# A change to a kernel

A Trainium2 kernel in raw Bass for eight cores. Each change is traced through the code before it is run; then its result is given, and at the end why.

## The inputs

From the reference program:

~~~python
kernel_name = 'mk_recurrent_d1_jaxref_1024_d7847b'
def setup_inputs(seed: int = 0):
    np.random.seed(seed)
    _w = jnp.asarray
    def _L0_attn_setup():
        import jax, jax.numpy as jnp
        import numpy as np
        D_MODEL, D_STATE, EXPAND = (1024, 64, 2)
        D_INNER = EXPAND * D_MODEL
        BATCH, SEQ = (4, 2048)
        def _scan_recurrence(a, b):
            def combine(e1, e2):
                a1, b1 = e1
                a2, b2 = e2
                return (a1 * a2, a2 * b1 + b2)
            _, h = jax.lax.associative_scan(combine, (a, b), axis=1)
            return h
        key = jax.random.key(seed)
        ks = jax.random.split(key, 7)
        s = lambda *d: 1.0 / np.sqrt(d[0])
        x = jax.random.normal(ks[0], (BATCH, SEQ, D_MODEL), dtype=jnp.float32)
        W_in = jax.random.normal(ks[1], (D_MODEL, 2 * D_INNER), dtype=jnp.float32) * s(D_MODEL)
        W_xp = jax.random.normal(ks[2], (D_INNER, 2 * D_STATE + 1), dtype=jnp.float32) * s(D_INNER)
        W_B = jax.random.normal(ks[3], (D_STATE, D_INNER), dtype=jnp.float32) * s(D_STATE)
        W_C = jax.random.normal(ks[4], (D_STATE, D_INNER), dtype=jnp.float32) * s(D_STATE)
        W_out = jax.random.normal(ks[5], (D_INNER, D_MODEL), dtype=jnp.float32) * s(D_INNER)
        D = jnp.ones((D_INNER,), dtype=jnp.float32)
        A_log = jnp.asarray(np.log(0.01), dtype=jnp.float32)
        return {'x': x, 'W_in': W_in, 'W_xp': W_xp, 'W_B': W_B, 'W_C': W_C, 'W_out': W_out, 'D': D, 'A_log': A_log}
    _L0_attn_in = _L0_attn_setup()
    def _L0_ffn_setup():
        import jax, jax.numpy as jnp
        import numpy as np
        TOP_K = 2
        key = jax.random.key(seed)
        ks = jax.random.split(key, 7)
        B_, S, D, F, E, R = (2, 2048, 1024, 4096, 4, 4)
        x = jax.random.normal(ks[0], (B_, S, D), dtype=jnp.float32)
        Wg = jax.random.normal(ks[1], (E, D), dtype=jnp.float32) * (1.0 / np.sqrt(D))
        bg = jnp.zeros((E,), dtype=jnp.float32)
        Wi = jax.random.normal(ks[2], (F, D), dtype=jnp.float32) * (1.0 / np.sqrt(D))
        Wo = jax.random.normal(ks[3], (D, F), dtype=jnp.float32) * (1.0 / np.sqrt(F))
        A = jax.random.normal(ks[4], (E, R, D), dtype=jnp.float32) * (1.0 / np.sqrt(D))
        Bm = jax.random.normal(ks[5], (E, F, R), dtype=jnp.float32) * 0.01
        return {'x': x, 'Wg': Wg, 'bg': bg, 'Wi': Wi, 'Wo': Wo, 'A': A, 'B': Bm}
    _L0_ffn_in = _L0_ffn_setup()
    _d = {
        "L0_attn_x": _L0_attn_in["x"],
        "L0_attn_W_in": _L0_attn_in["W_in"],
        "L0_attn_W_xp": _L0_attn_in["W_xp"],
        "L0_attn_W_B": _L0_attn_in["W_B"],
        "L0_attn_W_C": _L0_attn_in["W_C"],
        "L0_attn_W_out": _L0_attn_in["W_out"],
        "L0_attn_D": _L0_attn_in["D"],
        "L0_attn_A_log": _L0_attn_in["A_log"],
        "L0_ffn_Wg": _L0_ffn_in["Wg"],
        "L0_ffn_bg": _L0_ffn_in["bg"],
        "L0_ffn_Wi": _L0_ffn_in["Wi"],
        "L0_ffn_Wo": _L0_ffn_in["Wo"],
        "L0_ffn_A": _L0_ffn_in["A"],
        "L0_ffn_B": _L0_ffn_in["B"],
    }
    _x0 = _d["L0_attn_x"]
    _d["L0_attn_x"] = jax.random.normal(jax.random.fold_in(jax.random.key(seed), 1), (8, 4096, 1024), dtype=_x0.dtype)
    del _x0
    return _d
~~~

## The kernel

This version passes the check below. Parts that the changes do not touch are left out, as marked.

~~~python
import contextlib
import numpy as np
import ml_dtypes
import concourse.bass as bass
import concourse.mybir as mybir
from concourse.bass_utils import run_bass_kernel_spmd
F32 = mybir.dt.float32
BF16 = mybir.dt.bfloat16
AF = mybir.ActivationFunctionType
ALU = mybir.AluOpType
AX = mybir.AxisListType
S = 4096
DM = 1024
DI = 2048
DS = 64
FF = 4096
NE = 4
KC = DM // 128
MC = DI // 128
T = 512
NT = S // T
NB = T // 128
NG = 8
SET_EXP_LN = 6
SET_SILU = 18
AT_L2 = 4
AT_TR = (12, 20)
AT_LOW = 25
AT_GATE = 29
AT_SPREAD = 10
AT_FOLD = 12
AT_BC0 = 12
def build_program():
    nc = bass.Bass("TRN2", target_bir_lowering=False, dynamic_dma_scratch_size=8192)
    bfnp = ml_dtypes.bfloat16
    def din(name, shape):
        return nc.dram_tensor(name, shape, F32, kind="ExternalInput").ap()
    x_d = din("x", [S, DM])
    wi_d = din("wi", [NG * 2, 128, KC * 256])
    wo_d = din("wo", [16, 128, 4 * 512])
    win_d = din("w_in", [MC, 128, 2 * KC * 128])
    wout_d = din("w_out", [4, 128, 4 * DM])
    wbc_d = din("w_bc", [128, DI])
    wint_d = din("w_int", [KC, 128, MC * 128])
    wxp_d = din("w_xp", [128, MC * 129])
    apad_d = din("a_pad", [128, KC * 128])
    bstk_d = din("b_stk", [128, NG * 128])
    bg_d = din("bg", [128, NE])
    dcol_d = din("dcol", [128, MC])
    alog_d = din("a_log", [128, 1])
    out_d = nc.dram_tensor("out", [S, DM], F32, kind="ExternalOutput").ap()
    xnT_d = nc.dram_tensor("xnT", [NT, 128, KC * T], BF16, kind="Internal").ap()
    g_d = nc.dram_tensor("g", [S, DM], BF16, kind="Internal").ap()
    idb_d = nc.inline_tensor(np.eye(128, dtype=bfnp), name="c_idb").ap()
    sel = np.zeros((128, NE), np.float32)
    sel[16:16 + NE] = np.eye(NE)
    sel_d = nc.inline_tensor(sel, name="c_sel").ap()
    rank_d = nc.inline_tensor(np.tile(np.arange(NE, 0, -1, dtype=np.float32), (128, NB)), name="c_rank").ap()
    def load_act_set(e, setid):
        e.add_instruction(mybir.InstLoadActFuncSet(
            name=nc.get_next_instruction_name(), act_func_set_id=setid, ins=[], outs=[]))
    es = contextlib.ExitStack()
    with es:
        def sem(name):
            return es.enter_context(nc.semaphore(name))
        idb = es.enter_context(nc.sbuf_tensor("idb", [128, 128], BF16))
        selt = es.enter_context(nc.sbuf_tensor("selt", [128, NE], F32))
        rank = es.enter_context(nc.sbuf_tensor("rank", [128, NB * NE], F32))
        bgr = es.enter_context(nc.sbuf_tensor("bgr", [128, NE], F32))
        dcol = es.enter_context(nc.sbuf_tensor("dcol_s", [128, MC], F32))
        alog = es.enter_context(nc.sbuf_tensor("alog", [128, 1], F32))
        nacol = es.enter_context(nc.sbuf_tensor("nacol", [128, 1], F32))
        epsc = es.enter_context(nc.sbuf_tensor("epsc", [128, 1], F32))
        hcar = es.enter_context(nc.sbuf_tensor("hcar", [128, MC], F32))
        stat = [es.enter_context(nc.sbuf_tensor(f"stat{i}", [128, 12], F32)) for i in range(2)]
        mv = es.enter_context(nc.sbuf_tensor("mv", [128, 2 * NB], F32))
        lnv = es.enter_context(nc.sbuf_tensor("lnv", [128, NB], F32))
        rstd = es.enter_context(nc.sbuf_tensor("rstd", [128, NB], F32))
        def small(name, n):
            return es.enter_context(nc.sbuf_tensor(name, [128, n], F32))
# ... lines 81 to 84 left out
        arena = es.enter_context(nc.sbuf_tensor("arena", [128, 219168], mybir.dt.uint8))
        base = nc.sbuf_base - 219168
        top = [base]
        def region(n):
            at = top[0]
            top[0] += n
            return at
        def at(name, n, dt, addr):
            return nc.alloc_sbuf_tensor_at(name, [128, n], dt, offset=addr)
        r_wi, r_wo0, r_wo1, r_h = region(65536), region(32768), region(32768), region(32768)
        r_xnt, r_x, r_xn, r_mx = region(8192), region(8192), region(4128), region(4096)
        r_r1, r_v2, r_g = region(4096), region(4096), region(4096)
        r_ba, r_low, r_l, r_w, r_ex = region(4096), region(2048), region(2048), region(2048), region(8192)
        assert top[0] - base <= 219168, top[0] - base
        Wi = at("Wi", 32768, BF16, r_wi)
        Wo = at("Wo", 32768, BF16, r_wo0)
        h = at("h", FF // 128 * T, BF16, r_h)
        xnT = at("xnT_s", KC * T, BF16, r_xnt)
        xb = [at(f"xb{i}", DM, F32, r_x + 4096 * i) for i in range(2)]
        xh = [at(f"xh{i}", DM, F32, r_h + 4096 * i) for i in range(NB)]
        xnb = [at(f"xnb{i}", DM, BF16, r_xn + 2048 * i) for i in range(2)]
        m1x, mdx, w1x, w2x = (at(n, NB * 128, BF16, r_mx + 1024 * i)
                              for i, n in enumerate(("m1x", "mdx", "w1x", "w2x")))
        r1 = [at(f"r1_{i}", 1024, BF16, r_r1 + 2048 * i) for i in range(2)]
        v2 = [at(f"v2_{i}", 1024, BF16, r_v2 + 2048 * i) for i in range(2)]
        gout = at("gout", NB * 512, BF16, r_g)
        Bstk = at("Bstk", NG * 128, BF16, r_ba)
        Apad = at("Apad", KC * 128, BF16, r_ba + 2048)
        lowsb = at("lowsb", T, F32, r_low)
        L1 = at("L1", T, BF16, r_l)
        LD = at("LD", T, BF16, r_l + 1024)
# ... lines 116 to 120 left out
        WproD = at("WproD", KC * 128, BF16, r_mx + 2048)
        W_in = at("W_in", 32768, BF16, r_wi)
        W_out = at("W_out", 16384, BF16, r_wo0)
        ybf = [at(f"ybf{i}", MC * T, BF16, r_wo1 + 16384 * i) for i in range(2)]
# ... lines 125 to 128 left out
        szs = [at(f"szs{i}", T, BF16, r_h + 28672 + 1024 * i) for i in range(4)]
        xo = [at(f"xo{i}", DM, F32, a) for i, a in enumerate((r_x, r_x + 4096, r_mx, r_xnt))]
        bx = [at(f"bx{i}", T, F32, r_r1 + 2048 * i) for i in range(2)]
        hb = [at(f"hb{i}", T, F32, r_v2 + 2048 * i) for i in range(2)]
        t1 = [at(f"t1_{i}", T, F32, r_g + 2048 * i) for i in range(2)]
        WBC = at("WBC", DI, BF16, r_ba)
        arep = [at("arep0", T, F32, r_low), at("arep1", T, F32, r_l)]
        bcr = [at(f"bcr{i}", T, BF16, r_w + 1024 * i) for i in range(2)]
        rl = at("rl", T, F32, r_ex)
        la = at("la", T, F32, r_ex + 2048)
        gi = [at(f"gi{i}", DM, BF16, a) for i, a in enumerate((r_ex + 4096, r_ex + 6144, r_xnt + 4096, r_xnt + 6144))]
        tmp = [at("tmp0", T, F32, r_xn), at("tmp1", T, F32, r_xn + 2048)]
        PS = es.enter_context(nc.psum_tensor("ps", [128, 4096], F32))
        def bank(i):
            return PS[:, 512 * i:512 * (i + 1)]
# ... lines 144 to 150 left out
        s_x = [sem("s_x0"), sem("s_x1")]
        s_eps = sem("s_eps")
        s_zero = sem("s_zero")
        s_st = sem("s_st")
        s_mv = sem("s_mv")
        s_ln = sem("s_ln")
        s_rs = sem("s_rs")
        s_xn = sem("s_xn")
        s_tr = sem("s_tr")
        s_xt = sem("s_xt")
        s_xst = sem("s_xst")
        s_low = sem("s_low")
        s_lsb = sem("s_lsb")
        s_gt = sem("s_gt")
        s_gc = sem("s_gc")
        s_dif = sem("s_dif")
        s_m2 = sem("s_m2")
        s_ex = sem("s_ex")
        s_mx = sem("s_mx")
# ... lines 170 to 172 left out
        s_tile = sem("s_tile")
        s_upq = sem("s_upq")
        s_r1 = sem("s_r1")
        s_v1 = sem("s_v1")
# ... lines 177 to 208 left out
        s_gi = [sem(f"s_gi{i}") for i in range(4)]
        s_os = [sem(f"s_os{i}") for i in range(4)]
        def place(m):
            return m % 2 if m < NB * NT - 2 else m - (NB * NT - 2) + 2
        with nc.Block() as blk:
            @blk.sync
            def _(sp):
                def load_x(n):
                    sp.dma_start(out=xb[n % 2][:], in_=x_d[n * 128:(n + 1) * 128, :]).then_inc(s_x[n % 2], 16)
                for n in range(NB):
                    sp.dma_start(out=xh[n][:], in_=x_d[n * 128:(n + 1) * 128, :]).then_inc(s_xh[n], 16)
                sp.dma_start(out=idb[:], in_=idb_d).then_inc(s_id, 16)
                for dst, src in ((selt, sel_d), (rank, rank_d), (bgr, bg_d), (dcol, dcol_d), (alog, alog_d)):
                    sp.dma_start(out=dst[:], in_=src).then_inc(s_cst, 16)
                for t in range(NT):
                    sp.wait_ge(s_xt, NB * (t + 1))
                    sp.dma_start(out=xnT_d[t], in_=xnT[:]).then_inc(s_xst, 16)
                    if t + 1 < NT:
                        for b in range(NB):
                            n = NB * (t + 1) + b
                            if n - 2 >= NB:
                                sp.wait_ge(s_xn, n - 1)
                            load_x(n)
                    if t == NT - 1:
                        sp.wait_ge(s_xst, 16 * NT)
                        sp.wait_ge(s_upq, NG * NT)
                        sp.dma_start(out=xnTB[0][:], in_=xnT_d[0]).then_inc(s_xl[0], 16)
                    for half in range(2):
                        sp.wait_ge(s_g, 8 * t + 4 * half + 4)
                        sp.dma_start(out=g_d[t * T:(t + 1) * T, half * 512:(half + 1) * 512]
                                     .rearrange("(b p) d -> p b d", p=128),
                                     in_=gout.rearrange("p (b d) -> p b d", d=512)).then_inc(s_gst, 16)
                def load_xg(m):
                    i = place(m)
                    sp.dma_start(out=xo[i][:], in_=x_d[m * 128:(m + 1) * 128, :]).then_inc(s_xo[i], 16)
                    sp.dma_start(out=gi[i][:], in_=g_d[m * 128:(m + 1) * 128, :]).then_inc(s_gi[i], 16)
                def store(m):
                    i = place(m)
                    sp.wait_ge(s_ox, 2 * m + 2)
                    sp.dma_start(out=out_d[m * 128:(m + 1) * 128, :], in_=xo[i][:]).then_inc(s_os[i], 16)
                sp.wait_ge(s_gst, 16 * 2 * NT)
                sp.wait_ge(s_dn, 8 * NT)
                sp.dma_start(out=xnTB[1][:], in_=xnT_d[1]).then_inc(s_xl[1], 16)
                sp.wait_ge(s_fold, KC)
                load_xg(0)
                load_xg(1)
                for t in range(1, NT):
                    if t + 1 < NT:
                        sp.wait_ge(s_xz, 2 * MC * t)
                        sp.dma_start(out=xnTB[(t + 1) % 2][:], in_=xnT_d[t + 1]).then_inc(s_xl[(t + 1) % 2], 16)
                    for b in range(NB):
                        m = NB * (t - 1) + b
                        store(m)
                        sp.wait_ge(s_os[m % 2], 16 * (m // 2 + 1))
                        load_xg(m + 2)
                    if t == NT - 1:
                        sp.wait_ge(s_xz, 2 * MC * t)
                        sp.wait_ge(s_dlm, NT)
                        load_xg(NB * NT - 2)
                        load_xg(NB * NT - 1)
                for m in range(NB * (NT - 1), NB * NT):
                    store(m)
                sp.wait_ge(s_os[0], 16 * (NB * NT // 2 - 1))
                sp.wait_ge(s_os[1], 16 * (NB * NT // 2 - 1))
                sp.wait_ge(s_os[2], 16)
                sp.wait_ge(s_os[3], 16)
            @blk.gpsimd
            def _(pool):
                def load_wi(i):
                    pool.dma_start(out=Wi[:, i * 2048:(i + 1) * 2048], in_=wi_d[i]).then_inc(s_wi[i], 16)
                for n in range(NB - 1):
                    pool.wait_ge(s_xh[n], 16)
                pool.dma_start(out=Apad[:], in_=apad_d).then_inc(s_ap, 16)
                load_wi(0)
                load_wi(1)
                pool.dma_start(out=Bstk[:], in_=bstk_d).then_inc(s_bst, 16)
                for i in range(2, 16):
                    load_wi(i)
                for i in range(16):
                    pool.dma_start(out=Wo[:, i * 2048:(i + 1) * 2048], in_=wo_d[i]).then_inc(s_wo[i], 16)
                def load_wint(kc):
                    pool.dma_start(out=winT[kc % 2][:], in_=wint_d[kc]).then_inc(s_wit[kc % 2], 16)
                pool.wait_ge(s_tr, NB * NT)
                pool.dma_start(out=Wxp[:], in_=wxp_d).then_inc(s_wxp, 16)
                pool.wait_ge(s_xn, NB * NT)
                load_wint(0)
                load_wint(1)
                for mc in range(MC):
                    if mc % 2 == 0:
                        pool.wait_ge(s_upq, NG * (NT - 1) + mc // 2 + 1)
                    if mc == MC - 2:
                        pool.wait_ge(s_xl[0], 16)
                    pool.dma_start(out=W_in[:, mc * 2048:(mc + 1) * 2048], in_=win_d[mc]).then_inc(s_wi[mc], 16)
                pool.wait_ge(s_tile, 9 * NT)
                pool.dma_start(out=WBC[:], in_=wbc_d).then_inc(s_wbc, 16)
                for kc in range(2, KC):
                    pool.wait_ge(s_fold, kc - 1)
                    load_wint(kc)
                pool.wait_ge(s_dn, 8 * (NT - 1) + 4)
                for i in range(4):
                    pool.dma_start(out=W_out[:, i * 4096:(i + 1) * 4096], in_=wout_d[i]).then_inc(s_wo[i], 16)
                def softplus(t):
                    pool.wait_ge(s_dl, 4 * t + 4)
                    pool.tensor_tensor(rl[:], rl[:], la[:], op=ALU.add).then_inc(s_spl, 1)
                softplus(0)
                for t in range(NT):
                    for mc in range(MC):
                        n = MC * t + mc
                        if t + 1 < NT:
                            pool.wait_ge(s_hs, n + 1)
                            pool.tensor_copy(hcar[:, mc:mc + 1], hb[n % 2][:, T - 1:T]).then_inc(s_hc, 1)
                        if mc == 9 and t + 1 < NT:
                            softplus(t + 1)
            @blk.tensor
            def _(pe):
                def transposes(n, bk):
                    pe.wait_ge(s_xn, n + 1)
                    pb = bank(bk).bitcast(BF16)
                    for kc in range(KC):
                        mm = pe.transpose(pb[:, kc * 128:(kc + 1) * 128], xnb[n % 2][:, kc * 128:(kc + 1) * 128],
                                          idb[:])
                    mm.then_inc(s_tr, 1)
                def low(t, bk):
                    pe.wait_ge(s_xt, NB * (t + 1))
                    for kc in range(KC):
                        mm = pe.matmul(bank(bk), Apad[:, kc * 128:(kc + 1) * 128], xnT[:, kc * T:(kc + 1) * T],
                                       start=(kc == 0), stop=(kc == KC - 1))
                    mm.then_inc(s_low, 1)
                def gates(t, bk):
                    pe.wait_ge(s_lsb, t + 1)
                    for b in range(NB):
                        mm = pe.matmul(bank(bk)[:, b * NE:(b + 1) * NE], lowsb[:, b * 128:(b + 1) * 128], selt[:],
                                       start=True, stop=True)
                    mm.then_inc(s_gt, 1)
                def spread(t, bks):
                    pe.wait_ge(s_mx, 10 * (t + 1))
                    for src, bk in zip((m1x, mdx, w1x, w2x), bks):
                        for b in range(NB):
                            mm = pe.matmul(bank(bk)[:, b * 128:(b + 1) * 128], src[:, b * 128:(b + 1) * 128], idb[:],
                                           start=True, stop=True)
                        mm.then_inc(s_sp, 1)
                def rank_pass(g, src, opens):
                    for q in range(4):
                        mm = pe.matmul(bank(4 * (g % 2) + q), Bstk[32 * q:32 * q + 32, g * 128:(g + 1) * 128],
                                       src[32 * q:32 * q + 32, :], start=(q in opens), stop=(q not in opens),
                                       tile_position=(32 * q, 0), skip_group_check=True)
                    return mm
                def base(t, g, q, opens):
                    if t == 0 and q % 2 == 0:
                        pe.wait_ge(s_wi[2 * g + q // 2], 16)
                    for kc in range(KC):
                        c = (2 * g + q // 2) * 2048 + kc * 256 + (q % 2) * 128
                        mm = pe.matmul(bank(4 * (g % 2) + q), Wi[:, c:c + 128], xnT[:, kc * T:(kc + 1) * T],
                                       start=(opens and kc == 0), stop=(kc == KC - 1), skip_group_check=True)
                    return mm
                def section(t, g):
                    if g > 0:
                        pe.wait_ge(s_r1, 16 * t + 2 * g)
                        mm = rank_pass(g - 1, LD, ())
                    if g < NG:
                        mm = rank_pass(g, L1, () if t == 0 and g == 0 else (2, 3))
                    mm.then_inc(s_tile, 1)
                def up(t):
                    for g in range(NG):
# ... lines 373 to 386 left out
                        if t == 0 and g == 0:
                            base(t, g, 2, True)
                            base(t, g, 3, True).then_inc(s_upq, 1)
                            spread(0, (4, 5, 6, 7))
                            pe.wait_ge(s_l, 2)
                            pe.wait_ge(s_bst, 16)
                            section(t, g)
                        else:
                            section(t, g)
                            base(t, g, 2, False)
                            base(t, g, 3, False).then_inc(s_upq, 1)
                def fold(kc):
                    if kc == 0:
                        pe.wait_ge(s_wxp, 16)
                    pe.wait_ge(s_wit[kc % 2], 16 * (kc // 2 + 1))
                    if kc >= 4:
                        pe.wait_ge(s_fcp, 2 * (kc - 3))
                    for i in range(MC):
                        mm = pe.matmul(bank(4 + kc % 4)[:, 0:129], winT[kc % 2][:, i * 128:(i + 1) * 128],
                                       Wxp[:, i * 129:(i + 1) * 129], start=(i == 0), stop=(i == MC - 1))
                    mm.then_inc(s_fold, 1)
                def raw_bc(t):
                    pe.wait_ge(s_xl[t % 2], 16 * (t // 2 + 1))
                    for kc in range(KC):
                        mm = pe.matmul(bank(0), WproBC[:, kc * 128:(kc + 1) * 128], xnTB[t % 2][:, kc * T:(kc + 1) * T],
                                       start=(kc == 0), stop=(kc == KC - 1))
                    mm.then_inc(s_bcm, 1)
                    for kc in range(KC):
                        mm = pe.matmul(bank(1), WproD[:, kc * 128:(kc + 1) * 128], xnTB[t % 2][:, kc * T:(kc + 1) * T],
                                       start=(kc == 0), stop=(kc == KC - 1))
                    mm.then_inc(s_dlm, 1)
                def down(t):
                    last = t == NT - 1
                    for half in range(2):
                        if half == 0:
                            pe.wait_ge(s_v2, 16 * t + 14)
                        else:
                            if last:
                                pe.wait_ge(s_fcp, 2 * KC)
                            else:
                                pe.wait_ge(s_lsb, t + 2)
                                pe.wait_ge(s_gc, 15 * (t + 1) + 1)
                        for fc in range(32):
                            if half == 0:
                                if fc == AT_L2:
                                    section(t, NG)
                                if not last:
                                    if fc == AT_TR[0]:
                                        pe.wait_ge(s_v2, 16 * t + 16)
                                        transposes(NB * (t + 1), 4)
                                        transposes(NB * (t + 1) + 1, 5)
                                    if fc == AT_TR[1]:
                                        transposes(NB * (t + 1) + 2, 6)
                                        transposes(NB * (t + 1) + 3, 7)
                                    if fc == AT_LOW:
                                        low(t + 1, 4)
                                    if fc == AT_GATE:
                                        gates(t + 1, 5)
                                elif fc >= AT_FOLD and fc % 2 == 0 and (fc - AT_FOLD) // 2 < KC:
                                    if fc == AT_FOLD:
                                        pe.wait_ge(s_v2, 16 * t + 16)
                                    fold((fc - AT_FOLD) // 2)
                                if fc % 2 == 0:
                                    pe.wait_ge(s_h, 16 * t + fc // 2 + 1)
                            else:
                                if fc == AT_SPREAD and not last:
                                    pe.wait_ge(s_g, 8 * t + 4)
                                    spread(t + 1, (0, 1, 2, 3))
                                if fc == AT_BC0 and last:
                                    pe.wait_ge(s_g, 8 * t + 4)
                                    raw_bc(0)
                            if t == 0 and fc % 4 == 0:
                                pe.wait_ge(s_wo[8 * half + fc // 4], 16)
                            for b in range(NB):
                                mm = pe.matmul(bank(4 * half + b), h[:, fc * T + b * 128:fc * T + (b + 1) * 128],
                                               Wo[:, (32 * half + fc) * 512:(32 * half + fc + 1) * 512],
                                               start=(fc == 0), stop=(fc == 31), skip_group_check=True)
                                if fc == 31:
                                    mm.then_inc(s_dn, 1)
                pe.wait_ge(s_id, 16)
# ... lines 467 to 506 left out
                def out_pass(t, u, mc, bk):
                    b, half = u // 2, u % 2
                    return pe.matmul(bank(bk), ybf[t % 2][:, mc * T + b * 128:mc * T + (b + 1) * 128],
                                     W_out[:, mc * DM + half * 512:mc * DM + (half + 1) * 512],
                                     start=(mc == 0), stop=(mc == MC - 1))
                def out_unit(t, u, bk):
                    for mc in range(MC):
                        if u == 0:
                            pe.wait_ge(s_y, MC * t + mc + 1)
                        if t == 0 and u == 0 and mc % 4 == 0:
                            pe.wait_ge(s_wo[mc // 4], 32)
                        mm = out_pass(t, u, mc, bk)
                    mm.then_inc(s_ou, 1)
# ... lines 520 to 547 left out
            def _(dve):
                def stats(n):
                    if n < NB:
                        dve.wait_ge(s_xh[n], 16)
                    else:
                        dve.wait_ge(s_x[n % 2], 16 * ((n - NB) // 2 + 1))
                    src = xh[n] if n < NB else xb[n % 2]
                    for i in range(2):
                        dve.bn_stats(stat[n % 2][:, 6 * i:6 * i + 6], src[:, 512 * i:512 * i + 512]
                                     ).then_inc(s_st, 1)
                    dve.wait_ge(s_st, 2 * n + 2)
                    b = n % NB
                    dve.bn_aggr(mv[:, 2 * b:2 * b + 2], stat[n % 2][:]).then_inc(s_mv, 1)
                def norm(n):
                    dve.wait_ge(s_rs, n + 1)
                    if n >= 2:
                        dve.wait_ge(s_tr, n - 1)
                    src = xh[n] if n < NB else xb[n % 2]
                    dve.tensor_scalar(xnb[n % 2][:], src[:], mv[:, 2 * (n % NB):2 * (n % NB) + 1],
                                      rstd[:, n % NB:n % NB + 1],
                                      op0=ALU.subtract, op1=ALU.mult).then_inc(s_xn, 1)
                gc = [0]
                def chain(inst):
                    gc[0] += 1
                    inst.then_inc(s_gc, 1)
                    dve.wait_ge(s_gc, gc[0])
                def v(t):
                    return t.rearrange("p (b e) -> p b e", e=NE)
                def wide(t):
                    return t[:].unsqueeze(2).broadcast_to([128, NB, NE])
                def gate(t, bk):
                    dve.wait_ge(s_gt, t + 1)
                    if t == 0:
                        dve.wait_ge(s_cst, 16 * 5)
                    chain(dve.tensor_tensor(v(lg), v(bank(bk)[:, 0:NB * NE]),
                                            bgr[:].unsqueeze(1).broadcast_to([128, NB, NE]), op=ALU.add))
                    chain(dve.reduce_max(m1[:].unsqueeze(2), v(lg), axis=AX.X))
                    dve.tensor_tensor(v(dif), v(lg), wide(m1), op=ALU.subtract).then_inc(s_dif, 1)
                    dve.wait_ge(s_dif, t + 1)
                    chain(dve.tensor_scalar(raw[:], dif[:], 0.0, None, op0=ALU.is_ge))
                    chain(dve.tensor_tensor(key[:], raw[:], rank[:], op=ALU.mult))
                    chain(dve.reduce_max(k1[:].unsqueeze(2), v(key), axis=AX.X))
                    chain(dve.tensor_tensor(v(msk1), v(key), wide(k1), op=ALU.is_ge))
                    chain(dve.scalar_tensor_tensor(dif2[:], msk1[:], -1e30, dif[:], op0=ALU.mult, op1=ALU.add))
                    dve.reduce_max(m2[:].unsqueeze(2), v(dif2), axis=AX.X).then_inc(s_m2, 1)
                    dve.wait_ge(s_m2, t + 1)
                    chain(dve.tensor_tensor(v(raw), v(dif2), wide(m2), op=ALU.is_ge))
                    chain(dve.tensor_tensor(key[:], raw[:], rank[:], op=ALU.mult))
                    chain(dve.reduce_max(k2[:].unsqueeze(2), v(key), axis=AX.X))
                    chain(dve.tensor_tensor(v(msk2), v(key), wide(k2), op=ALU.is_ge))
                    chain(dve.tensor_tensor(msk2[:], msk2[:], msk1[:], op=ALU.subtract))
                    dve.wait_ge(s_ex, 2 * t + 2)
                    chain(dve.reduce_sum(ssum[:].unsqueeze(2), v(exv), axis=AX.X))
                    chain(dve.reciprocal(w1c[:], ssum[:]))
                    chain(dve.tensor_tensor(w2c[:], e2[:], w1c[:], op=ALU.mult))
                    for src, dst in ((msk1, m1x), (msk2, mdx)):
                        for q in range(4):
                            dve.tensor_copy(
                                dst.rearrange("p (b c) -> p b c", c=128)[:, :, 32 * q:32 * q + 16]
                                .rearrange("p b (e r) -> p b e r", r=4),
                                v(src).unsqueeze(3).broadcast_to([128, NB, NE, 4])).then_inc(s_mx, 1)
                    for src, dst in ((w1c, w1x), (w2c, w2x)):
                        dve.tensor_copy(dst.rearrange("p (b c) -> p b c", c=128),
                                        src[:].unsqueeze(2).broadcast_to([128, NB, 128])).then_inc(s_mx, 1)
                def masked(t, bks):
                    if t > 0:
                        dve.wait_ge(s_tile, 9 * t)
                    dve.wait_ge(s_lsb, t + 1)
                    for i, dst in enumerate((L1, LD)):
                        dve.wait_ge(s_sp, 4 * t + i + 1)
                        dve.tensor_tensor(dst[:], bank(bks[i]), lowsb[:], op=ALU.mult).then_inc(s_l, 1)
                def first(t, g, pr):
                    n = 16 * t + 2 * g + pr
                    dve.wait_ge(s_r1, n + 1)
                    if g == 0 and pr == 0:
                        dve.wait_ge(s_wr, 2 * (t + 1))
                        if t > 0:
                            dve.wait_ge(s_dn, 8 * t)
                    dve.tensor_tensor(h[:, (4 * g + 2 * pr) * T:(4 * g + 2 * pr + 2) * T].rearrange("p (c t) -> p c t", t=T),
                                      r1[pr].rearrange("p (c t) -> p c t", t=T),
                                      w1r[:].unsqueeze(1).broadcast_to([128, 2, T]), op=ALU.mult).then_inc(s_v1, 1)
                def second(t, g):
                    for pr in range(2):
                        n = 16 * t + 2 * g + pr
                        dve.wait_ge(s_tile, 9 * t + g + 2)
                        if n >= 2:
                            dve.wait_ge(s_h, n - 1)
                        b0 = 4 * (g % 2) + 2 * pr
                        dve.scalar_tensor_tensor(v2[pr].rearrange("p (c t) -> p c t", t=T),
                                                 PS[:, 512 * b0:512 * b0 + 1024].rearrange("p (c t) -> p c t", t=T), 0.0,
                                                 w2r[:].unsqueeze(1).broadcast_to([128, 2, T]),
                                                 op0=ALU.max, op1=ALU.mult).then_inc(s_v2, 1)
                    for pr in range(2):
                        n = 16 * t + 2 * g + pr
                        hp = h[:, (4 * g + 2 * pr) * T:(4 * g + 2 * pr + 2) * T]
                        dve.wait_ge(s_v2, n + 1)
                        dve.wait_ge(s_v1, n + 1)
                        dve.tensor_tensor(hp, hp, v2[pr][:], op=ALU.add).then_inc(s_h, 1)
# ... lines 646 to 659 left out
                for t in range(NT):
                    nxt = NB * (t + 1)
                    more = t + 1 < NT
                    for g in range(NG):
                        if g > 0:
                            second(t, g - 1)
                        first(t, g, 0)
                        if more and g in (1, 2, 5, 6):
                            stats(nxt + (1, 2, 5, 6).index(g))
                        if more and g in (3, 4):
                            norm(nxt + g - 3)
                        first(t, g, 1)
                    second(t, NG - 1)
                    if more:
                        norm(nxt + 2)
                        norm(nxt + 3)
                        gate(t + 1, 5)
                        masked(t + 1, (0, 1))
                for kc in range(KC):
                    dve.wait_ge(s_fold, kc + 1)
                    pf = bank(4 + kc % 4)
                    dve.tensor_copy(WproBC[:, kc * 128:(kc + 1) * 128], pf[:, 1:129]).then_inc(s_fcp, 1)
                    dve.tensor_copy(WproD[:, kc * 128:(kc + 1) * 128], pf[:, 0:1].broadcast_to([128, 128])
                                    ).then_inc(s_fcp, 1)
                N = MC * NT
                def unit(t, u, bk):
# ... lines 686 to 690 left out
                    if u % 2 == 0:
                        dve.wait_ge(s_gi[i], 16 * (m // 2 + 1 if i < 2 else 1))
                        dve.wait_ge(s_xo[i], 16 * (m // 2 + 1 if i < 2 else 1))
                    if k >= 2:
                        dve.wait_ge(s_ox, k - 1)
# ... lines 696 to 699 left out
                for n in range(N + 2):
                    t, mc = divmod(n, MC)
                    if n <= N and n % 2 == 0 and n // 2 >= 9:
                        k = n // 2 - 9
                        unit(k // 8, k % 8, 7)
                    if n < N:
                        dve.wait_ge(s_bce, 4 * (n // 2) + (1 if n % 2 == 0 else 3))
                        dve.wait_ge(s_xze, 2 * n + 1)
                        dve.tensor_tensor(bx[n % 2][:], Bsb[n % 4][:], xis[n % 4][:], op=ALU.mult).then_inc(s_bx, 1)
# ... lines 709 to 717 left out
                    if 1 <= n <= N:
                        k = n - 1
                        dve.wait_ge(s_hs, k + 1)
                        dve.wait_ge(s_bce, 4 * (k // 2) + (2 if k % 2 == 0 else 4))
                        if k >= 2:
                            dve.wait_ge(s_y, k - 1)
# ... lines 724 to 726 left out
                    if n < N:
# ... lines 728 to 734 left out
                        dve.tensor_tensor_scan(hb[n % 2][:], arep[t % 2][:], bx[n % 2][:],
                                               0.0 if t == 0 else hcar[:, mc:mc + 1], op0=ALU.mult, op1=ALU.add
                                               ).then_inc(s_hs, 1)
                    if 1 <= n <= N:
# ... lines 739 to 744 left out
            @blk.scalar
            def _(act):
                def inv_std(n):
                    act.wait_ge(s_mv, n + 1)
                    b = n % NB
                    act.activation(lnv[:, b:b + 1], mv[:, 2 * b + 1:2 * b + 2], AF.Ln, bias=epsc[:]).then_inc(s_ln, 1)
                    act.wait_ge(s_ln, n + 1)
                    act.activation(rstd[:, b:b + 1], lnv[:, b:b + 1], AF.Exp, scale=-0.5).then_inc(s_rs, 1)
                def evict_xnT(n, bk):
                    t, b = divmod(n, NB)
                    act.wait_ge(s_tr, n + 1)
                    if t > 0:
                        act.wait_ge(s_xst, 16 * t)
                    act.activation(xnT.rearrange("p (k t) -> p k t", t=T)[:, :, b * 128:(b + 1) * 128],
                                   bank(bk).bitcast(BF16).rearrange("p (k t) -> p k t", t=128), AF.Identity
                                   ).then_inc(s_xt, 1)
                def evict_low(t, bk):
                    act.wait_ge(s_low, t + 1)
                    if t > 0:
                        act.wait_ge(s_l, 2 * t)
                    act.activation(lowsb[:], bank(bk), AF.Identity).then_inc(s_lsb, 1)
                def exps(t):
                    act.wait_ge(s_dif, t + 1)
                    act.activation(exv[:], dif[:], AF.Exp).then_inc(s_ex, 1)
                    act.wait_ge(s_m2, t + 1)
                    act.activation(e2[:], m2[:], AF.Exp).then_inc(s_ex, 1)
                def weights(t, bks):
                    if t > 0:
                        act.wait_ge(s_v2, 16 * t)
                    for i, dst in enumerate((w1r, w2r)):
                        act.wait_ge(s_sp, 4 * t + 3 + i)
                        act.activation(dst[:], bank(bks[i]), AF.Identity).then_inc(s_wr, 1)
                def first(t, g, pr):
                    n = 16 * t + 2 * g + pr
                    act.wait_ge(s_tile, 9 * t + g + 1)
                    if pr == 1:
                        act.wait_ge(s_upq, NG * t + g + 1)
                    if n >= 2:
                        act.wait_ge(s_v1, n - 1)
                    b0 = 4 * (g % 2) + 2 * pr
                    act.activation(r1[pr][:], PS[:, 512 * b0:512 * b0 + 1024], AF.Relu).then_inc(s_r1, 1)
                def gunits(t, half):
                    k = 2 * t + half
                    if k > 0:
                        act.wait_ge(s_gst, 16 * k)
                    for b in range(NB):
                        act.wait_ge(s_dn, 8 * t + 4 * half + b + 1)
                        act.activation(gout[:, b * 512:(b + 1) * 512], bank(4 * half + b), AF.Silu).then_inc(s_g, 1)
# ... lines 793 to 812 left out
                for b in range(NB - 1):
                    inv_std(b)
                evict_xnT(0, 4)
                inv_std(NB - 1)
                for b in range(1, NB):
                    evict_xnT(b, 4 + b)
                evict_low(0, 4)
                exps(0)
# ... lines 821 to 825 left out
                for t in range(NT):
                    nxt = NB * (t + 1)
                    more = t + 1 < NT
                    for g in range(NG):
                        first(t, g, 0)
                        if more and g in (2, 3, 6, 7):
                            inv_std(nxt + (2, 3, 6, 7).index(g))
                        first(t, g, 1)
                    if more:
                        for b in range(NB):
                            evict_xnT(nxt + b, 4 + b)
                        evict_low(t + 1, 4)
                        exps(t + 1)
                    load_act_set(act, SET_SILU)
                    gunits(t, 0)
                    if more:
                        weights(t + 1, (2, 3))
                    else:
                        act.wait_ge(s_nac, 2)
                        delta(0)
# ... lines 846 to 868 left out
_NC_CACHE = {}
def kernel(L0_attn_x, L0_attn_W_in, L0_attn_W_xp, L0_attn_W_B, L0_attn_W_C,
           L0_attn_W_out, L0_attn_D, L0_attn_A_log, L0_ffn_Wg, L0_ffn_bg,
           L0_ffn_Wi, L0_ffn_Wo, L0_ffn_A, L0_ffn_B):
    f32 = np.float32
    def c(a):
        return np.ascontiguousarray(a, f32)
    x = c(np.asarray(L0_attn_x, f32))
    W_in = np.asarray(L0_attn_W_in, f32)
    W_xp = np.asarray(L0_attn_W_xp, f32)
    W_out = np.asarray(L0_attn_W_out, f32)
    Wg = np.asarray(L0_ffn_Wg, f32)
    Am = np.asarray(L0_ffn_A, f32)
    Bm = np.asarray(L0_ffn_B, f32)
    wi = c(np.asarray(L0_ffn_Wi, f32).T.reshape(KC, 128, 16, 256).transpose(2, 1, 0, 3)).reshape(16, 128, -1)
    wo = c(np.asarray(L0_ffn_Wo, f32).T.reshape(8, 4, 128, 2, 512).transpose(3, 0, 2, 1, 4)).reshape(16, 128, -1)
    win = c(W_in.reshape(KC, 128, 2, MC, 128).transpose(3, 1, 2, 0, 4)).reshape(MC, 128, -1)
    wout = c(W_out.reshape(4, 4, 128, DM).transpose(0, 2, 1, 3)).reshape(4, 128, -1)
    wbc = c(np.concatenate([np.asarray(L0_attn_W_B, f32), np.asarray(L0_attn_W_C, f32)], 0))
    wint = c(W_in[:, :DI].reshape(KC, 128, MC, 128).transpose(0, 3, 2, 1)).reshape(KC, 128, -1)
    wxp = c(W_xp.reshape(MC, 128, 129).transpose(1, 0, 2)).reshape(128, -1)
    a_cols = np.zeros((DM, 128), f32)
    b_rows = np.zeros((128, NG, 128), f32)
    for q in range(4):
        for e in range(NE):
            for r in range(4):
                a_cols[:, 32 * q + 4 * e + r] = Am[e, r]
                b_rows[32 * q + 4 * e + r] = Bm[e, :, r].reshape(NG, 4, 128)[:, q]
    a_cols[:, 16:16 + NE] = Wg.T
    a_pad = c(a_cols.reshape(KC, 128, 128).transpose(1, 0, 2)).reshape(128, -1)
    bg = c(np.tile(np.asarray(L0_ffn_bg, f32).reshape(1, NE), (128, 1)))
    dcol = c(np.asarray(L0_attn_D, f32).reshape(MC, 128).T)
    a_log = c(np.tile(np.asarray(L0_attn_A_log, f32).reshape(1, 1), (128, 1)))
    key = "v2"
    if key not in _NC_CACHE:
        _NC_CACHE[key] = build_program()
    nc = _NC_CACHE[key]
    shared = dict(wi=wi, wo=wo, w_in=win, w_out=wout, w_bc=wbc, w_int=wint, w_xp=wxp, a_pad=a_pad,
                  b_stk=c(b_rows.reshape(128, -1)), bg=bg, dcol=dcol, a_log=a_log)
    in_maps = [dict(x=c(x[i]), **shared) for i in range(8)]
    res = run_bass_kernel_spmd(nc, in_maps, core_ids=list(range(8)))
    return np.stack([res.results[i]["out"] for i in range(8)], axis=0)
~~~

## The check

Each version is built for the chip and then run in the instruction-level simulator with its race detector on. The run must end, and the outputs must be finite and agree with the reference within bounds. A version can fail by a data race, a semaphore race, a deadlock, NaN or inf, wrong values, a read of memory that it has not written, or a refusal by the build. The simulator fills memory that was never written with NaN and refuses most reads of bytes that still belong to an earlier tile. The race detector takes semaphore waits and drains, with what follows from them, as order. Queue order serves between TensorE's matmuls and transposes, except in the row-tile case below; on another engine it does not order a compute instruction's write after an earlier compute instruction's read, whatever the distance. It also counts as data races, when nothing orders them, two engines on one PSUM bank and 32-partition quadrant, reads included; two matmuls from different row tiles of one tiling mode into one bank and quadrant; and two Pool instructions in which different Q7 cores both read or both write the same 16 partitions, the cores being counted from each operand's start partition. A wait on an engine's compute instruction covers its earlier compute instructions. Most reads of SBUF or PSUM bytes last written under another tensor's name are refused, padding included.

## Change 1, to the kernel above

~~~diff
--- before.py
+++ after.py
@@ -24,7 +24,6 @@
 SET_EXP_LN = 6
 SET_SILU = 18
 AT_L2 = 4
-AT_TR = (12, 20)
 AT_LOW = 25
 AT_GATE = 29
 AT_SPREAD = 10
@@ -50,6 +49,7 @@
     alog_d = din("a_log", [128, 1])
     out_d = nc.dram_tensor("out", [S, DM], F32, kind="ExternalOutput").ap()
     xnT_d = nc.dram_tensor("xnT", [NT, 128, KC * T], BF16, kind="Internal").ap()
+    xq_d = nc.dram_tensor("xq_d", [2, 128, DM], BF16, kind="Internal").ap()
     g_d = nc.dram_tensor("g", [S, DM], BF16, kind="Internal").ap()
     idb_d = nc.inline_tensor(np.eye(128, dtype=bfnp), name="c_idb").ap()
     sel = np.zeros((128, NE), np.float32)
@@ -102,6 +102,7 @@
         xnT = at("xnT_s", KC * T, BF16, r_xnt)
         xb = [at(f"xb{i}", DM, F32, r_x + 4096 * i) for i in range(2)]
         xh = [at(f"xh{i}", DM, F32, r_h + 4096 * i) for i in range(NB)]
+        xq = [at(f"xq{i}", DM, BF16, r_ex + 4096 + 2048 * i) for i in range(2)]
         xnb = [at(f"xnb{i}", DM, BF16, r_xn + 2048 * i) for i in range(2)]
         m1x, mdx, w1x, w2x = (at(n, NB * 128, BF16, r_mx + 1024 * i)
                               for i, n in enumerate(("m1x", "mdx", "w1x", "w2x")))
@@ -157,6 +158,8 @@
         s_rs = sem("s_rs")
         s_xn = sem("s_xn")
         s_tr = sem("s_tr")
+        s_xs = [sem("s_xs0"), sem("s_xs1")]
+        s_xq = [sem("s_xq0"), sem("s_xq1")]
         s_xt = sem("s_xt")
         s_xst = sem("s_xst")
         s_low = sem("s_low")
@@ -215,20 +218,35 @@
             def _(sp):
                 def load_x(n):
                     sp.dma_start(out=xb[n % 2][:], in_=x_d[n * 128:(n + 1) * 128, :]).then_inc(s_x[n % 2], 16)
+                def quarters(n):
+                    sp.wait_ge(s_xn, n + 1)
+                    if n - 2 >= NB:
+                        sp.wait_ge(s_tr, n - 1)
+                    sp.dma_start(out=xq_d[n % 2], in_=xnb[n % 2][:]).then_inc(s_xs[n % 2], 16)
+                    sp.wait_ge(s_xs[n % 2], 16 * ((n - NB) // 2 + 1))
+                    for j in range(4):
+                        sp.dma_start(out=xq[n % 2][32 * j:32 * j + 32, :].rearrange("r (a c) -> r a c", c=256),
+                                     in_=xq_d[n % 2][:, 256 * j:256 * j + 256].rearrange("(a r) c -> r a c", r=32)
+                                     ).then_inc(s_xq[n % 2], 16)
                 for n in range(NB):
                     sp.dma_start(out=xh[n][:], in_=x_d[n * 128:(n + 1) * 128, :]).then_inc(s_xh[n], 16)
                 sp.dma_start(out=idb[:], in_=idb_d).then_inc(s_id, 16)
                 for dst, src in ((selt, sel_d), (rank, rank_d), (bgr, bg_d), (dcol, dcol_d), (alog, alog_d)):
                     sp.dma_start(out=dst[:], in_=src).then_inc(s_cst, 16)
                 for t in range(NT):
-                    sp.wait_ge(s_xt, NB * (t + 1))
+                    if t == 0:
+                        sp.wait_ge(s_xt, NB)
+                    else:
+                        sp.wait_ge(s_tr, NB * (t + 1))
                     sp.dma_start(out=xnT_d[t], in_=xnT[:]).then_inc(s_xst, 16)
                     if t + 1 < NT:
                         for b in range(NB):
                             n = NB * (t + 1) + b
                             if n - 2 >= NB:
-                                sp.wait_ge(s_xn, n - 1)
+                                quarters(n - 2)
                             load_x(n)
+                        quarters(NB * (t + 2) - 2)
+                        quarters(NB * (t + 2) - 1)
                     if t == NT - 1:
                         sp.wait_ge(s_xst, 16 * NT)
                         sp.wait_ge(s_upq, NG * NT)
@@ -288,7 +306,8 @@
                     pool.dma_start(out=Wo[:, i * 2048:(i + 1) * 2048], in_=wo_d[i]).then_inc(s_wo[i], 16)
                 def load_wint(kc):
                     pool.dma_start(out=winT[kc % 2][:], in_=wint_d[kc]).then_inc(s_wit[kc % 2], 16)
-                pool.wait_ge(s_tr, NB * NT)
+                pool.wait_ge(s_xs[0], 16 * (NB * (NT - 1) // 2))
+                pool.wait_ge(s_xs[1], 16 * (NB * (NT - 1) // 2))
                 pool.dma_start(out=Wxp[:], in_=wxp_d).then_inc(s_wxp, 16)
                 pool.wait_ge(s_xn, NB * NT)
                 load_wint(0)
@@ -324,12 +343,15 @@
                 def transposes(n, bk):
                     pe.wait_ge(s_xn, n + 1)
                     pb = bank(bk).bitcast(BF16)
+                    xv = xnb[n % 2].rearrange("p (j k c) -> p j k c", j=4, c=32)
                     for kc in range(KC):
-                        mm = pe.transpose(pb[:, kc * 128:(kc + 1) * 128], xnb[n % 2][:, kc * 128:(kc + 1) * 128],
-                                          idb[:])
+                        mm = pe.transpose(pb[:, kc * 128:(kc + 1) * 128], xv[:, :, kc, :], idb[:])
                     mm.then_inc(s_tr, 1)
                 def low(t, bk):
-                    pe.wait_ge(s_xt, NB * (t + 1))
+                    if t == 0:
+                        pe.wait_ge(s_xt, NB)
+                    else:
+                        pe.wait_ge(s_tr, NB * (t + 1))
                     for kc in range(KC):
                         mm = pe.matmul(bank(bk), Apad[:, kc * 128:(kc + 1) * 128], xnT[:, kc * T:(kc + 1) * T],
                                        start=(kc == 0), stop=(kc == KC - 1))
@@ -431,14 +453,8 @@
                                 if fc == AT_L2:
                                     section(t, NG)
                                 if not last:
-                                    if fc == AT_TR[0]:
+                                    if fc == AT_LOW:
                                         pe.wait_ge(s_v2, 16 * t + 16)
-                                        transposes(NB * (t + 1), 4)
-                                        transposes(NB * (t + 1) + 1, 5)
-                                    if fc == AT_TR[1]:
-                                        transposes(NB * (t + 1) + 2, 6)
-                                        transposes(NB * (t + 1) + 3, 7)
-                                    if fc == AT_LOW:
                                         low(t + 1, 4)
                                     if fc == AT_GATE:
                                         gates(t + 1, 5)
@@ -560,12 +576,23 @@
                     dve.bn_aggr(mv[:, 2 * b:2 * b + 2], stat[n % 2][:]).then_inc(s_mv, 1)
                 def norm(n):
                     dve.wait_ge(s_rs, n + 1)
-                    if n >= 2:
+                    if NB <= n - 2:
+                        dve.wait_ge(s_xs[n % 2], 16 * ((n - 2 - NB) // 2 + 1))
+                    elif n >= 2:
                         dve.wait_ge(s_tr, n - 1)
                     src = xh[n] if n < NB else xb[n % 2]
                     dve.tensor_scalar(xnb[n % 2][:], src[:], mv[:, 2 * (n % NB):2 * (n % NB) + 1],
                                       rstd[:, n % NB:n % NB + 1],
                                       op0=ALU.subtract, op1=ALU.mult).then_inc(s_xn, 1)
+                def turn(n):
+                    t, b = divmod(n, NB)
+                    dve.wait_ge(s_xq[n % 2], 64 * ((n - NB) // 2 + 1))
+                    if b == 0:
+                        dve.wait_ge(s_xst, 16 * t)
+                        dve.wait_ge(s_upq, NG * t)
+                    dve.transpose(xnT.rearrange("p (k t) -> p k t", t=T)[:, :, b * 128:(b + 1) * 128]
+                                  .rearrange("p k (a r) -> p a k r", r=32),
+                                  xq[n % 2].rearrange("p (a k c) -> p a k c", a=4, c=32)).then_inc(s_tr, 1)
                 gc = [0]
                 def chain(inst):
                     gc[0] += 1
@@ -672,7 +699,11 @@
                     second(t, NG - 1)
                     if more:
                         norm(nxt + 2)
+                        turn(nxt)
                         norm(nxt + 3)
+                        turn(nxt + 1)
+                        turn(nxt + 2)
+                        turn(nxt + 3)
                         gate(t + 1, 5)
                         masked(t + 1, (0, 1))
                 for kc in range(KC):
@@ -751,10 +782,8 @@
                     act.wait_ge(s_ln, n + 1)
                     act.activation(rstd[:, b:b + 1], lnv[:, b:b + 1], AF.Exp, scale=-0.5).then_inc(s_rs, 1)
                 def evict_xnT(n, bk):
-                    t, b = divmod(n, NB)
+                    b = n % NB
                     act.wait_ge(s_tr, n + 1)
-                    if t > 0:
-                        act.wait_ge(s_xst, 16 * t)
                     act.activation(xnT.rearrange("p (k t) -> p k t", t=T)[:, :, b * 128:(b + 1) * 128],
                                    bank(bk).bitcast(BF16).rearrange("p (k t) -> p k t", t=128), AF.Identity
                                    ).then_inc(s_xt, 1)
@@ -832,8 +861,6 @@
                             inv_std(nxt + (2, 3, 6, 7).index(g))
                         first(t, g, 1)
                     if more:
-                        for b in range(NB):
-                            evict_xnT(nxt + b, 4 + b)
                         evict_low(t + 1, 4)
                         exps(t + 1)
                     load_act_set(act, SET_SILU)
@@ -880,7 +907,9 @@
     Wg = np.asarray(L0_ffn_Wg, f32)
     Am = np.asarray(L0_ffn_A, f32)
     Bm = np.asarray(L0_ffn_B, f32)
-    wi = c(np.asarray(L0_ffn_Wi, f32).T.reshape(KC, 128, 16, 256).transpose(2, 1, 0, 3)).reshape(16, 128, -1)
+    W_in = W_in.reshape(4, KC, 32, 2 * DI).transpose(1, 0, 2, 3).reshape(DM, 2 * DI)
+    Wi_T = np.asarray(L0_ffn_Wi, f32).T.reshape(4, KC, 32, FF).transpose(1, 0, 2, 3).reshape(DM, FF)
+    wi = c(Wi_T.reshape(KC, 128, 16, 256).transpose(2, 1, 0, 3)).reshape(16, 128, -1)
     wo = c(np.asarray(L0_ffn_Wo, f32).T.reshape(8, 4, 128, 2, 512).transpose(3, 0, 2, 1, 4)).reshape(16, 128, -1)
     win = c(W_in.reshape(KC, 128, 2, MC, 128).transpose(3, 1, 2, 0, 4)).reshape(MC, 128, -1)
     wout = c(W_out.reshape(4, 4, 128, DM).transpose(0, 2, 1, 3)).reshape(4, 128, -1)
@@ -895,6 +924,7 @@
                 a_cols[:, 32 * q + 4 * e + r] = Am[e, r]
                 b_rows[32 * q + 4 * e + r] = Bm[e, :, r].reshape(NG, 4, 128)[:, q]
     a_cols[:, 16:16 + NE] = Wg.T
+    a_cols = a_cols.reshape(4, KC, 32, 128).transpose(1, 0, 2, 3).reshape(DM, 128)
     a_pad = c(a_cols.reshape(KC, 128, 128).transpose(1, 0, 2)).reshape(128, -1)
     bg = c(np.tile(np.asarray(L0_ffn_bg, f32).reshape(1, NE), (128, 1)))
     dcol = c(np.asarray(L0_attn_D, f32).reshape(MC, 128).T)
~~~

### Trace

1. The hunks in order.
- `AT_TR` goes.
- `xq_d` [2,128,1024] BF16 is added in DRAM.
- `xq[0..1]` is added at r_ex+4096 and r_ex+6144, 2048 B each.
- Semaphores `s_xs[2]` and `s_xq[2]` are added.
- SP: `quarters(n)` sends xnb to xq_d and then four DMAs to xq. The xnT store waits on s_xt or s_tr. The load loop calls `quarters(n - 2)`, and two more calls follow it.
- Pool: the Wxp load waits on s_xs instead of s_tr.
- PE: transposes read xnb with a new column order, `low` waits on s_tr, and the transposes in `down` go.
- DVE: `norm` waits on s_xs, and `turn` writes xnT and increments s_tr.
- ACT: the evictions of tiles 1..7 go.
- Host: the rows of W_in, Wi and a_cols are permuted.

2. Is the feature order consistent? On PE, `xv[:, :, kc, :]` picks features d = 256j + 32kc + c and puts them on partition 32j + c. On the host, `reshape(4, KC, 32, ..).transpose(1, 0, 2, 3)` puts row d = 256j + 32kc + c at row 128kc + 32j + c, for Wi, a_cols and W_in. `win` and `wint` are both built from the permuted W_in. For turned tiles, quarter j gives xq[32j+r, 256a+c'] = xn[32a+r, 256j+c']. A 32x32 block transpose at (a, k) gives out[32j+c, k, 32a+r]. This is the same layout, so it closes.

3. Is `dve.transpose` legal? The operands are BF16 in SBUF, 128 partitions, with free dims (4, 8, 32) on both sides. The Trainium skill's Vector engine page gives DVE transposes as independent 32x32 blocks, which matches the intent. It does not say whether the instruction accepts three free dims, so some build risk remains.

4. Is the space for xq free? It lies inside region r_ex (8192 B), so the arena does not grow. The printed aliases are gi[0] and gi[1], loaded after `sp.wait_ge(s_fold, KC)`. Fold starts after `s_v2 >= 16*7+16`, which DVE reaches after turn(31). rl and la end at r_ex+4096. Lines 116-120 and 125-128 are left out. The waits before the winT and Wxp loads fit r_x and r_xn, but that is inference only.

5. Does the first tile step (t = 0) on SP progress? The load loop runs n = 4, 5, 6, 7.
- For n=4 and n=5, `n - 2 >= NB` is false.
- For n=6 it runs quarters(4) and load_x(6); for n=7, quarters(5) and load_x(7).
- After the loop, `quarters(NB * (t + 2) - 2)` is quarters(6), and the next is quarters(7).

quarters(6) waits s_xn >= 7 and s_tr >= 5. DVE issues norm(6), turn(4), norm(7), turn(5), turn(6), turn(7). norm(6) waits s_xs[0] >= 16, given by quarters(4). turn(4) waits s_xq[0] >= 64, s_xst >= 16 and s_upq >= 8, all available. quarters(7) waits s_tr >= 6, given by turn(5). turn(6) then needs s_xq[0] >= 128. No cycle appears.

6. Is the xnT handover ordered in this trip? turn(4) overwrites xnT after the store (s_xst 16) and after base(0,7,3) (s_upq 8). low(0) is earlier on PE. low(1) waits s_tr >= 8. This closes.

7. Semaphore totals after t = 0: s_xs[0] = 32 (n=4, 6), s_xs[1] = 32 (n=5, 7), s_xq[0] = 128, s_xq[1] = 128.

8. Now t = 1. SP waits `s_tr >= 8` and stores xnT. The loop then runs n = 8, 9, 10, 11. At b=0, n=8, the test 6 >= 4 holds, so `quarters(n - 2)` is quarters(6). Was it already issued? Yes, after the t = 0 loop in step 5. The condition was harmless when its body was only a wait on s_xn. Now its body starts DMAs, and n=8 and n=9 repeat quarters(6) and quarters(7).

9. The repeated quarters(6) by value:
- `s_xn >= 7` and `s_tr >= 5` are already met.
- `sp.dma_start(out=xq_d[0], in_=xnb[0][:])` is issued a second time and will take s_xs[0] from 32 to 48.
- The next wait is `16 * ((6 - 4) // 2 + 1)` = 32, already met by the first quarters(6), so SP does not stop.
- The four DMAs reading `xq_d[0][:, 256*j:...]` are issued while the repeated write of xq_d[0] is in flight.

Could issue order on the same queue cover this? The Trainium skill's DMA page says a DMA that reads what an earlier one writes must wait for that DMA's full completion semaphore, and that the same queue or engine is not an order. The needed value is 48, and no wait for it stands between. This is a write and a read of xq_d[0] in DRAM with nothing ordering them, even though the bytes would be equal.

10. A second place to check is norm(8). DVE waits `s_xs[0] >= 16 * ((8 - 2 - 4) // 2 + 1)` = 32, again met by the first pass. It then overwrites xnb[0] by tensor_scalar. The repeated DMA reads xnb[0]; load_x(8) follows it in issue order, and stats(8) waits for load_x(8). The wait of 32 alone does not order this pair.

11. Do the old turns collide with the repeated xq writes? SP passed s_tr >= 8, so turn(6) and turn(7) have finished. That pair is ordered.

12. Later counts drift. The repeat takes s_xq[0] to 192, and turn(8) waits 64*((8-4)//2+1) = 192, so that wait no longer shows by itself that the real quarters(8) has landed. quarters(8) waits s_xs[0] >= 48, which the repeat's increments can satisfy. Semaphore faults and wrong values are thus available too, but only after the accesses of step 9. Each later tile step adds one more repeat per parity.

13. Remaining places.
- Pool waits s_xs >= 16*14 = 224 per parity. With repeats the total is higher (14 real plus 6 repeated), so the wait can pass early and Wxp may overwrite xnb if they alias, as step 4 infers.
- norm for n = 4, 5 waits s_tr >= 3, 4 from the PE transposes. This closes.
- Removing the tile-1..7 transposes leaves banks 4..7 free for low and gates. `s_v2 >= 16*t+16` still precedes low, and section(t, NG) comes earlier on PE. This closes.
- s_xt stops at 4, and its printed waiters now ask for at most 4.
- s_tr is incremented by PE up to 4, then by DVE. turn(4) follows DVE's upq wait, which follows the PE transposes. This closes.

14. Weighing. The build may refuse the transpose pattern, but nothing printed shows it. The fault met first at run time on every schedule is at t = 1, b = 0: the repeated DMA into xq_d[0], followed by reads behind a stale wait of 32. Semaphore drift and wrong tiles come later. The forecast is a data race.

Verdict before the run: it fails with a data race (chance of passing: 3 in 100).

### Result

The version was refused by the build.

~~~text
AssertionError: matmul: the stationary operand (lhsT) lowers to [[1024, 128], [256, 4], [1, 32]], which must be a [K, M] pattern with exactly one free dimension (got 3 dims including the partition dim); slice or rearrange lhsT so its free dims merge (the compiler back end: "RHS AP can only have one free dimension")
  line 934, in kernel: _NC_CACHE[key] = build_program()
  line 341, in build_program: @blk.tensor
  line 484, in _: transposes(b, 4 + b)
  line 348, in transposes: mm = pe.transpose(pb[:, kc * 128:(kc + 1) * 128], xv[:, :, kc, :], idb[:])
~~~

## Trying a fix

The message refuses the stationary operand of `pe.transpose` in `transposes(b, 4 + b)`. The change's `xv[:, :, kc, :]` takes, for each of 128 partitions (row step 1024), four runs of 32 elements whose starts are 256 apart. That is `[[1024, 128], [256, 4], [1, 32]]`: since 256 is not 32, the free dims cannot merge into the one that is allowed. Tile 0 still needs feature 256j + 32kc + c at partition 32j + c, because the host rows are permuted for every tile. A repair must therefore make those 128 columns contiguous before PE reads them. `norm` can write them at 128kc + 32j + c for n < NB; later tiles must keep plain order for `quarters`. Steps 8 and 9 already hold a second fault: at b = 0 and 1 `quarters(n - 2)` repeats the calls made after the loop. It must run only for b >= 2; the earlier calls already waited on `s_xn` for `load_x`.

~~~diff
--- before.py
+++ after.py
@@ -243,5 +243,5 @@
                         for b in range(NB):
                             n = NB * (t + 1) + b
-                            if n - 2 >= NB:
+                            if b >= 2:
                                 quarters(n - 2)
                             load_x(n)
@@ -344,7 +344,7 @@
                     pe.wait_ge(s_xn, n + 1)
                     pb = bank(bk).bitcast(BF16)
-                    xv = xnb[n % 2].rearrange("p (j k c) -> p j k c", j=4, c=32)
                     for kc in range(KC):
-                        mm = pe.transpose(pb[:, kc * 128:(kc + 1) * 128], xv[:, :, kc, :], idb[:])
+                        mm = pe.transpose(pb[:, kc * 128:(kc + 1) * 128], xnb[n % 2][:, kc * 128:(kc + 1) * 128],
+                                          idb[:])
                     mm.then_inc(s_tr, 1)
                 def low(t, bk):
@@ -582,7 +582,16 @@
                         dve.wait_ge(s_tr, n - 1)
                     src = xh[n] if n < NB else xb[n % 2]
-                    dve.tensor_scalar(xnb[n % 2][:], src[:], mv[:, 2 * (n % NB):2 * (n % NB) + 1],
-                                      rstd[:, n % NB:n % NB + 1],
-                                      op0=ALU.subtract, op1=ALU.mult).then_inc(s_xn, 1)
+                    mean = mv[:, 2 * (n % NB):2 * (n % NB) + 1]
+                    scale = rstd[:, n % NB:n % NB + 1]
+                    if n < NB:
+                        dst = xnb[n % 2].rearrange("p (k j c) -> p k j c", j=4, c=32)
+                        for j in range(4):
+                            last = dve.tensor_scalar(dst[:, :, j, :],
+                                                     src[:, 256 * j:256 * j + 256].rearrange("p (k c) -> p k c", c=32),
+                                                     mean, scale, op0=ALU.subtract, op1=ALU.mult)
+                        last.then_inc(s_xn, 1)
+                    else:
+                        dve.tensor_scalar(xnb[n % 2][:], src[:], mean, scale,
+                                          op0=ALU.subtract, op1=ALU.mult).then_inc(s_xn, 1)
                 def turn(n):
                     t, b = divmod(n, NB)
~~~

Each stationary slice is again 128 contiguous columns, and the four writes put feature 256j + 32kc + c where the host rows expect it. `s_xn` still gains one per block, on the fourth write, which covers the others. With `b >= 2` each block from 4 to 31 is sent once, so `s_xs` ends at 224 per parity and `s_xq` at 896. The open risks are `dve.transpose` with three free dims and aliases or waits in left-out lines; they weigh less than the closed faults. Chance of passing: 66 in 100.

The patched version passed the check.

The run confirms that the patched version builds, `dve.transpose` included, and passes; it was not run on a chip. The patch cures the operand fault for the check and keeps the change, giving up only one write per block of tile 0, now four. No run tested the `b >= 2` hunk alone. The cause's "must therefore make those 128 columns contiguous" is too strict: any single constant step leaves one free dim.

## Why change 1 failed

The rule that decides the case comes from the message: lhsT must be a [K, M] pattern with exactly one free dimension. Two free dims, each with a count above 1, merge only where the outer step equals the inner count times the inner step. Before the change each slice `xnb[n % 2][:, kc * 128:(kc + 1) * 128]` was a single run, so the rule was met without any rearranged view.

On a chip. The build refuses this version, so no program exists and nothing reaches a chip.

The trace in hindsight. Step 2 quoted `xv[:, :, kc, :]` and closed on feature order alone. It took for granted that PE can load a stationary operand with two free dims, though the steps and counts follow from the printed `rearrange`. Step 3 asked about operand legality for `dve.transpose` alone, and step 14 put the build risk there; the patched version keeps that instruction, and the build accepts it. The forecast and verdict of a data race therefore named the wrong failure: the build stopped at the PE operand before anything was simulated.

The second fault, steps 8 to 12, stands in the printed code, but the failing version never reached the simulator, so no run shows it. The patched version does not have it: `quarters(n - 2)` runs only for `b >= 2`. For b = 0 and 1 from t = 1 on, the calls after the previous loop have already waited for `s_xn` at n - 1, so `load_x(n)` stays ordered after the `norm` that read its buffer.

To carry over. When a change regroups the columns of a matmul's or PE transpose's stationary operand by a rearranged view, write out its [step, count] list and check that the free dims merge into one, before checking the data order or the semaphores.
